# A change to a kernel

A Trainium2 kernel in Tile for eight cores. Each change is traced through the code before it is run; then its result is given, and at the end why.

## The inputs

From the reference program:

~~~python
kernel_name = 'mk_conv_seq_d2_conv_nchw512_80eca2'
~~~

The reference program's inputs, by name, type and shape, before any split over the cores:

~~~text
x: bfloat16 [8, 512, 32, 32]
L0_conv_Wq: bfloat16 [512, 512]
L0_conv_bq: bfloat16 [512]
L0_conv_Wk: bfloat16 [512, 512]
L0_conv_bk: bfloat16 [512]
L0_conv_Wv: bfloat16 [512, 512]
L0_conv_bv: bfloat16 [512]
L0_conv_Wo: bfloat16 [512, 512]
L0_conv_bo: bfloat16 [512]
L0_conv_gamma: bfloat16 [512]
L0_conv_beta: bfloat16 [512]
L1_conv_gamma: bfloat16 [512]
L1_conv_beta: bfloat16 [512]
L1_conv_w_qkv: bfloat16 [1536, 512]
L1_conv_b_qkv: bfloat16 [1536]
L1_conv_w_proj: bfloat16 [512, 512]
L1_conv_b_proj: bfloat16 [512]
~~~

## The kernel

This version passes the check below. Lines that stand in the diff are not repeated here, as marked.

~~~python
import contextlib
import concourse.bass as bass
import concourse.tile as tile
from concourse import mybir
from concourse.libnrt import PhysicalAddress, get_dma_mask_from_physical, logical_to_physical_core_id
from concourse.masks import make_identity
BF = mybir.dt.bfloat16
F32 = mybir.dt.float32
ALU = mybir.AluOpType
ACTF = mybir.ActivationFunctionType
AX = mybir.AxisListType
ET = mybir.EngineType
EPS = 1e-5
def input_shard_spec():
    return {"x": (("core_a", "core_b", "hbm"), None, None, None)}
def kernel(tc, ins, outs):
    nc = tc.nc
    out = outs[0]
    V, S, G, T = nc.vector, nc.scalar, nc.gpsimd, nc.tensor
    groups = [list(range(8))]
    with tc.sbuf_pool(name="const", bufs=1) as cp, tc.sbuf_pool(name="work", bufs=2) as wp:
        with tc.sbuf_pool(name="l0", bufs=1) as lp:
            xs = lp.tile([128, 4, 1024], BF, name="xs")
            xv = ins["x"][0].rearrange("(k p) h w -> p k (h w)", p=128)
            for k in range(4):
                (nc.sync if k % 2 == 0 else nc.scalar).dma_start(out=xs[:, k, :], in_=xv[:, k, :])
            wnat = {}
            for i, n in enumerate(("Wv", "Wq", "Wk", "Wo")):
                w = lp.tile([128, 4, 512], BF, name="n" + n)
# ... lines 30 to 67 stand in the diff
                            pattern=[[-16, 8], [0, 16]], channel_multiplier=1)
            G.affine_select(out=gavg[:], in_=gavg[:], compare_op=ALU.is_ge, fill=0.0, base=15,
                            pattern=[[16, 8], [0, 16]], channel_multiplier=-1)
# ... lines 71 to 87 stand in the diff
                if cnt[0] % 2:
                    V.tensor_copy(dst, src)
# ... lines 90 to 166 stand in the diff
                        evac(bsb[:, p, :], ps[:])
                        T.matmul(pc[:, p:p + 1], lhsT=mbd[:, p, :], rhs=colb("L0_conv_bk", p), start=True, stop=True)
                    V.tensor_copy(c1[:], pc[:, 0:4])
                    at = lp.tile([128, 4, 512], BF, name="at")
                    for o in range(4):
                        ps = pm.tile([128, 512], F32, name="ps")
                        for p in range(4):
                            T.matmul(ps[:], lhsT=bsb[:, p, o * 128:(o + 1) * 128], rhs=woT[:, p, :],
                                     start=p == 0, stop=p == 3)
                        V.tensor_tensor(out=at[:, o, :], in0=ps[:], in1=identp[:, 384 - 128 * o:896 - 128 * o], op=ALU.add)
                    for c in range(4):
                        for p in range(4):
                            T.matmul(pc[:, 4 + c:5 + c], lhsT=woT[:, p, c * 128:(c + 1) * 128], rhs=c1[:, p:p + 1],
# ... lines 180 to 186 stand in the diff
                            for k in range(4):
                                T.matmul(ps[:], lhsT=at[:, k, c * 128:(c + 1) * 128], rhs=xs[:, k, h * 512:(h + 1) * 512],
                                         start=k == 0, stop=k == 3)
# ... lines 190 to 245 stand in the diff
                            T.matmul(pcp[:, c:c + 1], lhsT=wpT[:, k, c * 128:(c + 1) * 128], rhs=colb("L1_conv_b_qkv", 8 + k),
                                     start=k == 0, stop=k == 3)
                    V.tensor_tensor(out=dz, in0=pcp[:, 0:4], in1=d_, op=ALU.add)
                    V.tensor_tensor(out=dz, in0=dz, in1=col("L1_conv_b_proj"), op=ALU.add)
                    zr = cp.tile([128, 4, 1024], F32, name="zr")
# ... lines 251 to 283 stand in the diff
                    T.matmul(ps[:], lhsT=xn[:, k, s * 128:(s + 1) * 128], rhs=wT[:, k, 1024:1536],
# ... lines 285 to 325 stand in the diff
                    dst = logical_to_physical_core_id(base, arm.node_id_4)
# ... lines 327 to 363 stand in the diff
~~~

## The check

Each version is built for the chip and then run in the instruction-level simulator with its race detector on. The run must end, and the outputs must be finite and agree with the reference within bounds. A version can fail by a data race, a semaphore race, a deadlock, NaN or inf, wrong values, a read of memory that it has not written, or a refusal by the build. The simulator fills memory that was never written with NaN and refuses most reads of bytes that still belong to an earlier tile. Tile gives a tile its slot at its first write; tiles of one tag take their slots in the order in which the code first writes them, while other ready work may be reordered; a deadlock over slots is found when the kernel is built.

## Change 1, to the kernel above

~~~diff
--- before.py
+++ after.py
@@ -30,38 +30,56 @@
                 (nc.sync if i % 2 == 0 else nc.scalar).dma_start(
                     out=w[:], in_=ins["L0_conv_" + n].rearrange("(k p) o -> p k o", p=128))
                 wnat[n] = w
-            vecs = [("L0_conv_bq", 4), ("L0_conv_bk", 4), ("L0_conv_gamma", 4), ("L0_conv_beta", 4),
+            ident = cp.tile([128, 128], BF, name="ident")
+            make_identity(nc, ident[:])
+            S.preload_act_table_set("natural_log_exp_and_others")
+            epst = cp.tile([128, 1], F32, name="epst")
+            V.memset(epst[:], EPS)
+            half = cp.tile([128, 4], F32, name="half")
+            V.memset(half[:], 0.5)
+            xT = lp.tile([128, 8, 514], BF, name="xT")
+            V.memset(xT[:, :, 0:2], 1.0)
+            xh = cp.tile([128, 4, 3], BF, name="xh")
+            V.memset(xh[:], 0.0)
+            lrow = lp.tile([128, 512], BF, name="lrow")
+            V.memset(lrow[:], 0.0)
+            rrow = lp.tile([128, 512], BF, name="rrow")
+            V.memset(rrow[:], 0.0)
+            rsc = cp.tile([128, 1], F32, name="rsc")
+            vecs = [("L0_conv_bk", 4), ("L0_conv_gamma", 4), ("L0_conv_beta", 4),
                     ("L1_conv_gamma", 4), ("L1_conv_beta", 4), ("L1_conv_b_proj", 4), ("L1_conv_b_qkv", 12)]
-            vrow = lp.tile([40, 128], BF, name="vrow")
+            bq2 = lp.tile([2, 512], BF, name="bq2")
+            V.memset(bq2[:], 0.0)
+            bv2 = lp.tile([2, 512], BF, name="bv2")
+            G.dma_start(out=bq2[1:2, :], in_=ins["L0_conv_bq"][:].unsqueeze(0))
+            G.dma_start(out=bv2[:], in_=ins["L0_conv_bv"][:].unsqueeze(0).to_broadcast([2, 512]))
+            vrow = lp.tile([36, 128], BF, name="vrow")
             vo = {}
             off = 0
             for n, c in vecs:
-                nc.gpsimd.dma_start(out=vrow[off:off + c, :], in_=ins[n].rearrange("(k p) -> k p", p=128))
+                G.dma_start(out=vrow[off:off + c, :], in_=ins[n].rearrange("(k p) -> k p", p=128))
                 vo[n] = off
                 off += c
-            bvb = lp.tile([128, 512], BF, name="bvb")
-            nc.gpsimd.dma_start(out=bvb[:], in_=ins["L0_conv_bv"][:].unsqueeze(0).to_broadcast([128, 512]))
             wq1 = lp.tile([128, 12, 512], BF, name="wq1")
             wqv = ins["L1_conv_w_qkv"].rearrange("(k p) o -> p k o", p=128)
             for i in range(3):
                 nc.sync.dma_start(out=wq1[:, 4 * i:4 * i + 4, :], in_=wqv[:, 4 * i:4 * i + 4, :])
             wp1 = lp.tile([128, 4, 512], BF, name="wp1")
             nc.scalar.dma_start(out=wp1[:], in_=ins["L1_conv_w_proj"].rearrange("(k p) o -> p k o", p=128))
-            ident = cp.tile([128, 128], BF, name="ident")
-            make_identity(nc, ident[:])
             identp = lp.tile([128, 896], BF, name="identp")
             G.memset(identp[:], 0.0)
             G.tensor_copy(identp[:, 384:512], ident[:])
-            ones = cp.tile([128, 1], BF, name="ones")
-            V.memset(ones[:], 1.0)
-            xT = lp.tile([128, 8, 514], BF, name="xT")
-            V.memset(xT[:, :, 512:514], 1.0)
-            mbd = lp.tile([128, 4, 128], BF, name="mbd")
-            V.memset(mbd[:], 0.0)
+            bmask = lp.tile([128, 2, 64], BF, name="bmask")
+            G.memset(bmask[:], 1.0)
+            G.affine_select(out=bmask[:], in_=bmask[:], compare_op=ALU.is_ge, fill=0.0, base=0,
+                            pattern=[[-64, 2], [0, 64]], channel_multiplier=1)
+            G.affine_select(out=bmask[:], in_=bmask[:], compare_op=ALU.is_ge, fill=0.0, base=63,
+                            pattern=[[64, 2], [0, 64]], channel_multiplier=-1)
+            G.memset(rsc[:], 1024.0)
+            G.affine_select(out=rsc[:], in_=rsc[:], compare_op=ALU.is_ge, fill=1.0, base=-1,
+                            pattern=[[0, 1]], channel_multiplier=1)
             vaug = cp.tile([128, 8, 8, 65], BF, name="vaug")
             G.memset(vaug[:, :, :, 64:65], 1.0)
-            mhalf = cp.tile([128, 4], F32, name="mhalf")
-            V.memset(mhalf[:], -0.5)
             gavg = cp.tile([128, 8, 16], F32, name="gavg")
             G.memset(gavg[:], 1.0 / 16.0)
             G.affine_select(out=gavg[:], in_=gavg[:], compare_op=ALU.is_ge, fill=0.0, base=0,
@@ -71,17 +89,19 @@
             y = cp.tile([128, 4, 1024], BF, name="y")
             wT = cp.tile([128, 4, 1536], BF, name="wT")
             wpT = cp.tile([128, 4, 512], BF, name="wpT")
-            vcol = cp.tile([128, 40], F32, name="vcol")
-            vcolb = cp.tile([128, 40], BF, name="vcolb")
-            mv = cp.tile([128, 4, 2], F32, name="mv")
-            snd = cp.tile([128, 4, 3], F32, name="snd")
-            every = cp.tile([128, 8, 12], F32, name="every")
+            vcol = cp.tile([128, 36], F32, name="vcol")
+            vcolb = cp.tile([128, 36], BF, name="vcolb")
+            every = cp.tile([128, 8, 48], F32, name="every")
+            st = cp.tile([128, 4, 2, 6], F32, name="st")
             def col(n, i=0, c=4):
                 o = vo[n] + i
                 return vcol[:, o:o + c]
             def colb(n, i=0, c=1):
                 o = vo[n] + i
                 return vcolb[:, o:o + c]
+            def rsqrt_eps(dst, var):
+                S.activation(out=dst, in_=var, func=ACTF.Ln, bias=epst[:])
+                S.activation(out=dst, in_=dst, func=ACTF.Exp, scale=-0.5)
             cnt = [0]
             def evac(dst, src):
                 cnt[0] += 1
@@ -90,77 +110,74 @@
                 else:
                     S.copy(dst, src)
             with tc.psum_pool(name="ptr", bufs=3) as ptr:
-                def transp(dst, src_fn, n=4, rows=128):
-                    pt = ptr.tile([128, 512], BF, name="pt")
+                def transp(dst, src_fn, n=4):
+                    pt = ptr.tile([128, 1024], BF, name="pt")
                     for i in range(n):
                         T.transpose(pt[:, i * 128:(i + 1) * 128], src_fn(i), ident[:])
                     evac(dst, pt[:, :n * 128])
+                wvT = lp.tile([128, 4, 512], BF, name="wvT")
+                wqT = lp.tile([128, 4, 512], BF, name="wqT")
+                woT = lp.tile([128, 4, 512], BF, name="woT")
+                gsb = lp.tile([128, 4, 512], BF, name="gsb")
                 with tc.psum_pool(name="pg", bufs=1) as pg:
-                    gps = [pg.tile([128, 513 - 128 * i if i else 512], F32, name=f"g{i}") for i in range(4)]
-                    xh0 = pg.tile([128, 1], F32, name="xh0")
-                    for j in range(8):
-                        transp(xT[:, j, 0:512], lambda i: xs[:, i, j * 128:(j + 1) * 128])
-                        for i in range(4):
-                            T.matmul(gps[i][:], lhsT=xT[:, j, i * 128:(i + 1) * 128],
-                                     rhs=xT[:, j, i * 128:(513 if i else 512)], start=j == 0, stop=j == 7)
-                        T.matmul(xh0[:], lhsT=xT[:, j, 0:128], rhs=xT[:, j, 512:513], start=j == 0, stop=j == 7)
-                    wvT = lp.tile([128, 4, 512], BF, name="wvT")
-                    wqT = lp.tile([128, 4, 512], BF, name="wqT")
-                    woT = lp.tile([128, 4, 512], BF, name="woT")
-                    gsb = lp.tile([128, 4, 512], BF, name="gsb")
-                    xh = cp.tile([128, 4], BF, name="xh")
-                    for i in range(4):
-                        evac(gsb[:, i, i * 128:512], gps[i][:, 0:512 - 128 * i])
-                    V.tensor_copy(xh[:, 0:1], xh0[:])
-                    for i in range(1, 4):
-                        V.tensor_copy(xh[:, i:i + 1], gps[i][:, 512 - 128 * i:513 - 128 * i])
-                    xhb = lp.tile([128, 4, 128], BF, name="xhb")
-                    for i in range(4):
-                        V.tensor_copy(xhb[:, i, :], xh[:, i:i + 1].to_broadcast([128, 128]))
+                    gps = [pg.tile([128, 129 + 128 * i if i < 3 else 512], F32, name=f"g{i}") for i in range(4)]
+                    xh3 = pg.tile([128, 1], F32, name="xh3")
+                    for i in range(4):
+                        pt = ptr.tile([128, 1024], BF, name="pt")
+                        for j in range(8):
+                            T.transpose(pt[:, j * 128:(j + 1) * 128], xs[:, i, j * 128:(j + 1) * 128], ident[:])
+                        for g in range(2):
+                            evac(xT[:, 4 * g:4 * g + 4, 2 + i * 128:130 + i * 128],
+                                 pt[:, 512 * g:512 * g + 512].rearrange("p (a b) -> p a b", a=4))
+                        for j in range(8):
+                            T.matmul(gps[i][:], lhsT=xT[:, j, 2 + i * 128:130 + i * 128],
+                                     rhs=xT[:, j, (2 if i == 3 else 1):130 + 128 * i], start=j == 0, stop=j == 7)
+                            if i == 3:
+                                T.matmul(xh3[:], lhsT=xT[:, j, 2 + i * 128:130 + i * 128], rhs=xT[:, j, 1:2],
+                                         start=j == 0, stop=j == 7)
+                        o = 0 if i == 3 else 1
+                        evac(gsb[:, i, 0:128 * (i + 1)], gps[i][:, o:o + 128 * (i + 1)])
+                        V.tensor_copy(xh[:, i, 1:2], xh3[:] if i == 3 else gps[i][:, 0:1])
                     for i in range(4):
                         transp(wvT[:, i, :], lambda e: wnat["Wv"][:, e, i * 128:(i + 1) * 128])
-                    for j in range(1, 4):
-                        transp(gsb[:, j, 0:j * 128], lambda i: gsb[:, i, j * 128:(j + 1) * 128], n=j)
                     for i in range(4):
                         transp(wqT[:, i, :], lambda e: wnat["Wq"][:, e, i * 128:(i + 1) * 128])
-                    pv = ptr.tile([128, 512], BF, name="pt")
-                    T.transpose(pv[:, 0:40], vrow[:], ident[0:40, 0:40])
-                    V.tensor_copy(vcol[:], pv[:, 0:40])
-                    V.tensor_copy(vcolb[:], pv[:, 0:40])
-                with tc.psum_pool(name="pm", bufs=3) as pm, tc.psum_pool(name="pm2", bufs=1) as pm2:
-                    t1 = lp.tile([128, 4, 4, 130], BF, name="t1")
-                    for k in range(4):
-                        V.tensor_copy(t1[:, k, :, 128:129], xh[:, k:k + 1].unsqueeze(1).to_broadcast([128, 4, 1]))
+                    for j in range(3):
+                        transp(gsb[:, j, (j + 1) * 128:512], lambda i: gsb[:, j + 1 + i, j * 128:(j + 1) * 128], n=3 - j)
+                    pv = ptr.tile([128, 1024], BF, name="pt")
+                    T.transpose(pv[:, 0:36], vrow[:], ident[0:36, 0:36])
+                    V.tensor_copy(vcol[:], pv[:, 0:36])
+                    V.tensor_copy(vcolb[:], pv[:, 0:36])
+                with tc.psum_pool(name="pm", bufs=4) as pm, tc.psum_pool(name="pm2", bufs=1) as pm2:
+                    t1 = lp.tile([128, 4, 512], BF, name="t1")
                     for o in range(4):
                         ps = pm.tile([128, 512], F32, name="ps")
                         for k in range(4):
                             T.matmul(ps[:], lhsT=gsb[:, k, o * 128:(o + 1) * 128], rhs=wvT[:, k, :],
                                      start=k == 0, stop=k == 3)
-                        evac(t1[:, o, :, 0:128], ps[:].rearrange("p (a b) -> p a b", a=4))
-                    vrb = lp.tile([128, 512], F32, name="vrb")
+                        evac(t1[:, o, :], ps[:])
                     ps = pm.tile([128, 512], F32, name="ps")
                     for k in range(4):
-                        T.matmul(ps[:], lhsT=xhb[:, k, :], rhs=wvT[:, k, :], start=k == 0, stop=k == 3)
-                    V.scalar_tensor_tensor(out=vrb[:], in0=bvb[:], scalar=1024.0, in1=ps[:], op0=ALU.mult, op1=ALU.add)
+                        T.matmul(ps[0:2, :], lhsT=xh[:, k, 1:3], rhs=wqT[:, k, :], start=k == 0, stop=k == 3)
+                    V.tensor_tensor(out=lrow[0:2, :], in0=ps[0:2, :], in1=bq2[:], op=ALU.add)
+                    ps = pm.tile([128, 512], F32, name="ps")
+                    for k in range(4):
+                        T.matmul(ps[0:2, :], lhsT=xh[:, k, 0:2], rhs=wvT[:, k, :], start=k == 0, stop=k == 3)
+                    V.scalar_tensor_tensor(out=rrow[0:2, :], in0=bv2[:], scalar=rsc[0:2, :], in1=ps[0:2, :],
+                                           op0=ALU.mult, op1=ALU.add)
+                    for i in range(4):
+                        transp(woT[:, i, :], lambda c: wnat["Wo"][:, c, i * 128:(i + 1) * 128])
                     bsb = lp.tile([128, 4, 512], BF, name="bsb")
                     c1 = cp.tile([128, 4], BF, name="c1")
+                    mbd = lp.tile([128, 4, 128], BF, name="mbd")
                     pc = pm2.tile([128, 8], F32, name="pc")
+                    psm = pm.tile([128, 512], F32, name="ps")
                     for p in range(4):
-                        ps = pm.tile([128, 512], F32, name="ps")
+                        q = slice(p * 128, (p + 1) * 128)
                         for k in range(4):
-                            T.matmul(ps[:, 0:129], lhsT=wqT[:, k, p * 128:(p + 1) * 128], rhs=t1[:, k, p, 0:129],
-                                     start=k == 0, stop=k == 3)
-                        tmp = wp.tile([128, 64], F32, name="mtmp")
-                        for r in range(2):
-                            q = slice(64 * r, 64 * r + 64)
-                            e = slice(p * 128 + 64 * r, p * 128 + 64 * r + 64)
-                            V.scalar_tensor_tensor(out=tmp[q, :], in0=bvb[q, e], scalar=ps[q, 128:129], in1=ps[q, q],
-                                                   op0=ALU.mult, op1=ALU.add)
-                            V.scalar_tensor_tensor(out=mbd[q, p, q], in0=vrb[q, e],
-                                                   scalar=vcol[q, vo["L0_conv_bq"] + p:vo["L0_conv_bq"] + p + 1],
-                                                   in1=tmp[q, :], op0=ALU.mult, op1=ALU.add)
-                    for i in range(4):
-                        transp(woT[:, i, :], lambda c: wnat["Wo"][:, c, i * 128:(i + 1) * 128])
+                            T.matmul(psm[:, q], lhsT=wqT[:, k, q], rhs=t1[:, k, q], start=k == 0, stop=False)
+                        T.matmul(psm[:, q], lhsT=lrow[:, q], rhs=rrow[:, q], start=False, stop=True)
+                        V.tensor_tensor(out=mbd[:, p, :], in0=psm[:, q], in1=bmask[:].rearrange("p a b -> p (a b)"), op=ALU.mult)
                     for p in range(4):
                         ps = pm.tile([128, 512], F32, name="ps")
                         T.matmul(ps[:], lhsT=mbd[:, p, :], rhs=wnat["Wk"][:, p, :], start=True, stop=True)
@@ -180,7 +197,6 @@
                                      start=p == 0, stop=p == 3)
                     cvec = cp.tile([128, 4], F32, name="cvec")
                     V.tensor_copy(cvec[:], pc[:, 4:8])
-                    st = cp.tile([128, 4, 2, 6], F32, name="st")
                     for c in range(4):
                         for h in range(2):
                             ps = pm.tile([128, 512], F32, name="ps")
@@ -190,56 +206,63 @@
                             V.bn_stats(out=st[:, c, h, :], in_=ps[:])
                             S.activation(out=y[:, c, h * 512:(h + 1) * 512], in_=ps[:], func=ACTF.Identity,
                                          bias=cvec[:, c:c + 1])
-                        V.bn_aggr(out=mv[:, c, :], in_=st[:, c, :, :].rearrange("p a b -> p (a b)"))
-                    V.tensor_tensor(out=mv[:, :, 0], in0=mv[:, :, 0], in1=cvec[:], op=ALU.add)
-                    V.memset(snd[:, :, 0], 1024.0)
-                    V.tensor_copy(snd[:, :, 1], mv[:, :, 0])
-                    V.tensor_scalar(out=snd[:, :, 2], in0=mv[:, :, 1], scalar1=1024.0, scalar2=None, op0=ALU.mult)
+                        stm = st[:, c, :, :].rearrange("p a (b e) -> p (a b) e", b=2)[:, :, 1]
+                        V.tensor_scalar(out=stm, in0=stm, scalar1=cvec[:, c:c + 1], scalar2=None, op0=ALU.add)
                     with tc.collective(replica_groups=groups, shared_outs=[every[:]], sems=1) as cc:
                         (recv,) = cc.sems
-                        inc = cc.remote_dma_broadcast_einops(every[:], snd[:].rearrange("p a b -> p (a b)"),
+                        inc = cc.remote_dma_broadcast_einops(every[:], st[:].rearrange("p a b c -> p (a b c)"),
                                                              remote_sem=recv, repeat="R p f -> S p R f")
                         cc.wait_inc(recv, inc, acquire=[every[:]])
+                    mv = cp.tile([128, 4, 2], F32, name="mv")
+                    for c in range(4):
+                        V.bn_aggr(out=mv[:, c, :], in_=st[:, c, :, :].rearrange("p a b -> p (a b)"))
+                    md = cp.tile([128, 2, 4], F32, name="md")
+                    G.tensor_tensor(out=md[:, 1, :], in0=mv[:, :, 1], in1=half[:], op=ALU.pow)
                     for i in range(4):
                         for g in range(3):
                             transp(wT[:, i, g * 512:(g + 1) * 512], lambda e: wq1[:, 4 * g + e, i * 128:(i + 1) * 128])
                     for i in range(4):
                         transp(wpT[:, i, :], lambda e: wp1[:, e, i * 128:(i + 1) * 128])
                     gmv = cp.tile([128, 4, 2], F32, name="gmv")
+                    ev = every[:].rearrange("p r (c f) -> p r c f", c=4)
                     for c in range(4):
-                        V.bn_aggr(out=gmv[:, c, :], in_=every[:, :, 3 * c:3 * c + 3])
-                    sm = cp.tile([128, 16, 4], F32, name="sm")
-                    veps, rstd, a_, d_, mE, t0, s_, t_, gv, grs, s1, dz = (sm[:, i, :] for i in range(12))
-                    mz2 = cp.tile([128, 2, 4], F32, name="mz2")
-                    V.tensor_scalar(out=veps, in0=gmv[:, :, 1], scalar1=EPS, scalar2=None, op0=ALU.add)
-                    G.tensor_tensor(out=rstd, in0=veps, in1=mhalf[:], op=ALU.pow)
+                        V.bn_aggr(out=gmv[:, c, :], in_=ev[:, :, c, :])
+                    sm = cp.tile([128, 8, 4], F32, name="sm")
+                    rstd, a_, d_, t0, gv, grs, t_, dz = (sm[:, i, :] for i in range(8))
+                    rsqrt_eps(rstd, gmv[:, :, 1])
+                    V.tensor_tensor(out=md[:, 0, :], in0=mv[:, :, 0], in1=gmv[:, :, 0], op=ALU.subtract)
                     V.tensor_tensor(out=a_, in0=rstd, in1=col("L0_conv_gamma"), op=ALU.mult)
+                    pr = cp.tile([128, 2, 4], F32, name="pr")
+                    mz = cp.tile([128, 3, 4], F32, name="mz")
+                    V.tensor_tensor(out=pr[:], in0=md[:], in1=a_.unsqueeze(1).to_broadcast([128, 2, 4]), op=ALU.mult)
+                    V.tensor_tensor(out=pr[:, 0, :], in0=pr[:, 0, :], in1=col("L0_conv_beta"), op=ALU.add)
+                    V.tensor_tensor(out=mz[:, 1:3, :], in0=pr[:], in1=pr[:], op=ALU.mult)
+                    pgn = pm2.tile([128, 8], F32, name="pc")
+                    ga = gavg[:].rearrange("p a b -> p (a b)")
+                    T.matmul(pgn[:, 0:4], lhsT=ga, rhs=pr[:, 0, :], start=True, stop=True)
+                    T.matmul(pgn[:, 4:8], lhsT=ga, rhs=mz[:, 1, :], start=True, stop=False)
+                    T.matmul(pgn[:, 4:8], lhsT=ga, rhs=mz[:, 2, :], start=False, stop=True)
+                    sd = cp.tile([128, 2, 4], F32, name="sd")
                     V.tensor_tensor(out=t0, in0=gmv[:, :, 0], in1=a_, op=ALU.mult)
                     V.tensor_tensor(out=d_, in0=col("L0_conv_beta"), in1=t0, op=ALU.subtract)
-                    V.tensor_tensor(out=t0, in0=mv[:, :, 0], in1=a_, op=ALU.mult)
-                    V.tensor_tensor(out=mz2[:, 0, :], in0=t0, in1=d_, op=ALU.add)
-                    V.tensor_tensor(out=t0, in0=a_, in1=a_, op=ALU.mult)
-                    V.tensor_tensor(out=t0, in0=t0, in1=mv[:, :, 1], op=ALU.mult)
-                    V.tensor_tensor(out=mE, in0=mz2[:, 0, :], in1=mz2[:, 0, :], op=ALU.mult)
-                    V.tensor_tensor(out=mz2[:, 1, :], in0=t0, in1=mE, op=ALU.add)
-                    pgn = pm2.tile([128, 8], F32, name="pc")
-                    T.matmul(pgn[:], lhsT=gavg[:].rearrange("p a b -> p (a b)"), rhs=mz2[:].rearrange("p a b -> p (a b)"),
-                             start=True, stop=True)
-                    gs = cp.tile([128, 2, 4], F32, name="gs")
-                    V.tensor_copy(gs[:].rearrange("p a b -> p (a b)"), pgn[:])
-                    V.tensor_tensor(out=gv, in0=gs[:, 0, :], in1=gs[:, 0, :], op=ALU.mult)
-                    V.tensor_tensor(out=gv, in0=gs[:, 1, :], in1=gv, op=ALU.subtract)
-                    V.tensor_scalar(out=gv, in0=gv, scalar1=0.0, scalar2=EPS, op0=ALU.max, op1=ALU.add)
-                    G.tensor_tensor(out=grs, in0=gv, in1=mhalf[:], op=ALU.pow)
-                    V.tensor_tensor(out=s1, in0=grs, in1=col("L1_conv_gamma"), op=ALU.mult)
-                    V.tensor_tensor(out=s_, in0=s1, in1=a_, op=ALU.mult)
-                    V.tensor_tensor(out=t0, in0=d_, in1=gs[:, 0, :], op=ALU.subtract)
-                    V.tensor_tensor(out=t0, in0=t0, in1=s1, op=ALU.mult)
-                    V.tensor_tensor(out=t_, in0=t0, in1=col("L1_conv_beta"), op=ALU.add)
+                    V.tensor_tensor(out=sd[:, 0, :], in0=a_, in1=col("L1_conv_gamma"), op=ALU.mult)
+                    gm = cp.tile([128, 4], F32, name="gm")
+                    V.tensor_copy(gm[:], pgn[:, 0:4])
+                    V.tensor_tensor(out=t0, in0=gm[:], in1=gm[:], op=ALU.mult)
+                    V.tensor_tensor(out=gv, in0=pgn[:, 4:8], in1=t0, op=ALU.subtract)
+                    V.tensor_scalar(out=gv, in0=gv, scalar1=0.0, scalar2=None, op0=ALU.max)
+                    rsqrt_eps(grs, gv)
+                    V.tensor_tensor(out=sd[:, 1, :], in0=d_, in1=gm[:], op=ALU.subtract)
+                    V.tensor_tensor(out=sd[:, 1, :], in0=sd[:, 1, :], in1=col("L1_conv_gamma"), op=ALU.mult)
+                    V.tensor_tensor(out=sd[:], in0=sd[:], in1=grs.unsqueeze(1).to_broadcast([128, 2, 4]), op=ALU.mult)
+                    V.tensor_tensor(out=t_, in0=sd[:, 1, :], in1=col("L1_conv_beta"), op=ALU.add)
                     xn = cp.tile([128, 4, 1024], BF, name="xn")
-                    for k in range(4):
-                        V.tensor_scalar(out=xn[:, k, :], in0=y[:, k, :], scalar1=s_[:, k:k + 1], scalar2=t_[:, k:k + 1],
-                                        op0=ALU.mult, op1=ALU.add)
+                    for h in range(2):
+                        hs = slice(h * 512, (h + 1) * 512)
+                        S.activation(out=xn[:, 3, hs], in_=y[:, 3, hs], func=ACTF.Identity, scale=sd[:, 0, 3:4], bias=t_[:, 3:4])
+                        for k in range(3):
+                            V.tensor_scalar(out=xn[:, k, hs], in0=y[:, k, hs], scalar1=sd[:, 0, k:k + 1], scalar2=t_[:, k:k + 1],
+                                            op0=ALU.mult, op1=ALU.add)
                     pcp = pm2.tile([128, 8], F32, name="pc")
                     for c in range(4):
                         for k in range(4):
@@ -251,33 +274,26 @@
                     for k in range(4):
                         G.tensor_scalar(out=zr[:, k, :], in0=y[:, k, :], scalar1=a_[:, k:k + 1], scalar2=dz[:, k:k + 1],
                                         op0=ALU.mult, op1=ALU.add)
+        chunks = [(0, 512), (512, 256), (768, 256)]
         qsb = cp.tile([128, 4, 1024], BF, name="qsb")
         ksb = cp.tile([128, 4, 1024], BF, name="ksb")
-        aT = cp.tile([128, 2, 4, 512], BF, name="aT")
-        a_sb = cp.tile([128, 2, 4, 512], BF, name="a_sb")
-        o_sb = cp.tile([128, 2, 4, 512], BF, name="o_sb")
-        ov = out.rearrange("b (k p) h w -> k p b (h w)", p=128)
-        with tc.psum_pool(name="psS", bufs=2) as psS, tc.psum_pool(name="psA", bufs=2) as psA, \
-                tc.psum_pool(name="psM", bufs=2) as psM, tc.sbuf_pool(name="pp", bufs=2, reuse_waits="tile") as ppool, tc.sbuf_pool(name="l1", bufs=1, reuse_waits="tile") as l1, \
-                contextlib.ExitStack() as es:
-            rcv = l1.tile([128, 2, 4, 7, 512], BF, name="rcv")
+        aT = cp.tile([128, 4, 1024], BF, name="aT")
+        a_sb = cp.tile([128, 8, 512], BF, name="a_sb")
+        o_sb = cp.tile([128, 8, 512], BF, name="o_sb")
+        ov = out.rearrange("b (k p) h w -> p b k (h w)", p=128)
+        with tc.psum_pool(name="psS", bufs=3) as psS, tc.psum_pool(name="psM", bufs=2) as psM, \
+                tc.sbuf_pool(name="pp", bufs=2, reuse_waits="tile") as ppool, \
+                tc.sbuf_pool(name="l1", bufs=1, reuse_waits="tile") as l1, contextlib.ExitStack() as es:
+            rcv = l1.tile([128, 8, 7, 512], BF, name="rcv")
             cc = es.enter_context(tc.collective(replica_groups=groups, shared_outs=[rcv[:]], sems=8))
-            def q_group(p, h):
+            def qk_group(w, p, h):
                 ps = psM.tile([128, 512], F32, name="ps")
                 for k in range(4):
-                    T.matmul(ps[:], lhsT=wT[:, k, p * 128:(p + 1) * 128], rhs=xn[:, k, h * 512:(h + 1) * 512],
-                             start=k == 0, stop=k == 3)
-                o = vo["L1_conv_b_qkv"] + p
-                V.tensor_scalar(out=qsb[:, p, h * 512:(h + 1) * 512], in0=ps[:], scalar1=vcol[:, o:o + 1], scalar2=None,
-                                op0=ALU.add)
-            def k_group(p, h):
-                ps = psM.tile([128, 512], F32, name="ps")
-                for k in range(4):
-                    T.matmul(ps[:], lhsT=wT[:, k, 512 + p * 128:512 + (p + 1) * 128], rhs=xn[:, k, h * 512:(h + 1) * 512],
-                             start=k == 0, stop=k == 3)
-                o = vo["L1_conv_b_qkv"] + 4 + p
-                V.tensor_scalar(out=ksb[:, p, h * 512:(h + 1) * 512], in0=ps[:], scalar1=vcol[:, o:o + 1], scalar2=None,
-                                op0=ALU.add)
+                    T.matmul(ps[:], lhsT=wT[:, k, 512 * w + p * 128:512 * w + (p + 1) * 128],
+                             rhs=xn[:, k, h * 512:(h + 1) * 512], start=k == 0, stop=k == 3)
+                o = vo["L1_conv_b_qkv"] + 4 * w + p
+                V.tensor_scalar(out=(qsb, ksb)[w][:, p, h * 512:(h + 1) * 512], in0=ps[:], scalar1=vcol[:, o:o + 1],
+                                scalar2=None, op0=ALU.add)
             def v_group(s):
                 ps = psM.tile([128, 512], F32, name="ps")
                 for k in range(4):
@@ -285,41 +301,63 @@
                              start=k == 0, stop=k == 3)
                 V.tensor_copy(vaug[:, s, :, 0:64], ps[:].rearrange("p (a b) -> p a b", a=8))
             P = {}
-            def s_step(p, h, s):
-                if (p, h) not in P:
-                    P[p, h] = ppool.tile([128, 8, 2, 512], BF, name="P")
-                ps = psS.tile([128, 2, 512], F32, name="s")
-                for r in range(2):
-                    q = slice(64 * r, 64 * r + 64)
-                    T.matmul(ps[:, r, :], lhsT=ksb[q, p, s * 128:(s + 1) * 128], rhs=qsb[q, p, h * 512:(h + 1) * 512],
-                             start=True, stop=True)
-                S.activation(out=P[p, h][:, s, :, :], in_=ps[:], func=ACTF.Exp, scale=0.125)
+            def s_batch(p, ch, b):
+                t0_, n = chunks[ch]
+                m = 512 // n
+                if (p, ch) not in P:
+                    P[p, ch] = ppool.tile([128, 8, 2, 512], BF, name="P")
+                slots = []
+                for i in range(2):
+                    s0 = (2 * b + i) * m
+                    ps = psS.tile([128, 2, 512], F32, name="s")
+                    for j in range(m):
+                        for r in range(2):
+                            q = slice(64 * r, 64 * r + 64)
+                            T.matmul(ps[:, r, j * n:(j + 1) * n], lhsT=ksb[q, p, (s0 + j) * 128:(s0 + j + 1) * 128],
+                                     rhs=qsb[q, p, t0_:t0_ + n], start=True, stop=True)
+                    slots.append((s0, ps))
+                for s0, ps in slots:
+                    S.activation(out=P[p, ch][:, s0:s0 + m, :, 0:n].rearrange("p s r n -> p r s n"),
+                                 in_=ps[:].rearrange("p r (s n) -> p r s n", n=n), func=ACTF.Exp, scale=0.125)
             av = {}
-            def av_group(p, h, g):
-                r, tt = g // 4, g % 4
+            def av_group(p, ch, g):
+                t0_, n = chunks[ch]
+                m = n // 128
+                r, tt = g // m, g % m
                 if tt == 0:
-                    av[r] = psA.tile([128, 4, 65], F32, name="av")
+                    av[r] = psM.tile([128, 512], F32, name="ps")
+                a = av[r][:, 0:m * 65].rearrange("p (t c) -> p t c", c=65)
                 for s in range(8):
-                    T.matmul(av[r][:, tt, :], lhsT=P[p, h][:, s, r, tt * 128:(tt + 1) * 128],
+                    T.matmul(a[:, tt, :], lhsT=P[p, ch][:, s, r, tt * 128:(tt + 1) * 128],
                              rhs=vaug[:, s, 2 * p + r, :], start=s == 0, stop=s == 7)
-                if tt == 3:
+                if tt == m - 1:
                     rc = wp.tile([128, 4, 1], F32, name="rc")
-                    V.reciprocal(rc[:], av[r][:, :, 64:65])
-                    V.tensor_tensor(out=a_sb[:, h, :, (2 * p + r) * 64:(2 * p + r + 1) * 64], in0=av[r][:, :, 0:64],
-                                    in1=rc[:].to_broadcast([128, 4, 64]), op=ALU.mult)
-            def at_group(h, k):
-                pt = psM.tile([128, 512], BF, name="ps")
-                for t in range(4):
-                    T.transpose(pt[:, t * 128:(t + 1) * 128], a_sb[:, h, t, k * 128:(k + 1) * 128], ident[:])
-                V.tensor_copy(aT[:, h, k, :], pt[:])
-            def proj_group(h, c):
+                    V.reciprocal(rc[:, 0:m, :], a[:, :, 64:65])
+                    V.tensor_tensor(out=a_sb[:, t0_ // 128:t0_ // 128 + m, (2 * p + r) * 64:(2 * p + r + 1) * 64],
+                                    in0=a[:, :, 0:64], in1=rc[:, 0:m, :].to_broadcast([128, m, 64]), op=ALU.mult)
+            def at_group(ch, k):
+                t0_, n = chunks[ch]
+                pt = psM.tile([128, 1024], BF, name="ps")
+                for t in range(n // 128):
+                    T.transpose(pt[:, t * 128:(t + 1) * 128], a_sb[:, t0_ // 128 + t, k * 128:(k + 1) * 128], ident[:])
+                V.tensor_copy(aT[:, k, t0_:t0_ + n], pt[:, 0:n])
+            def piece(ch, i):
+                return (i, [i]) if ch == 0 else (2 + 2 * ch + i, [2 * i, 2 * i + 1])
+            def proj_group(ch, i):
+                t0_, n = chunks[ch]
+                pi, cs = piece(ch, i)
                 ps = psM.tile([128, 512], F32, name="ps")
-                for k in range(4):
-                    T.matmul(ps[:], lhsT=wpT[:, k, c * 128:(c + 1) * 128], rhs=aT[:, h, k, :], start=k == 0, stop=k == 3)
-                V.tensor_tensor(out=o_sb[:, h, c, :], in0=ps[:], in1=zr[:, c, h * 512:(h + 1) * 512], op=ALU.add)
-                send(h, c)
-            def send(h, c):
-                sem = cc.sems[h * 4 + c]
+                for j, c in enumerate(cs):
+                    for k in range(4):
+                        T.matmul(ps[:, j * n:(j + 1) * n], lhsT=wpT[:, k, c * 128:(c + 1) * 128], rhs=aT[:, k, t0_:t0_ + n],
+                                 start=k == 0, stop=k == 3)
+                V.tensor_tensor(out=o_sb[:, pi, :].rearrange("p (c t) -> p c t", t=n), in0=ps[:].rearrange("p (c t) -> p c t", t=n),
+                                in1=zr[:, cs[0]:cs[-1] + 1, t0_:t0_ + n], op=ALU.add)
+                send(ch, i)
+            def send(ch, i):
+                t0_, n = chunks[ch]
+                pi, cs = piece(ch, i)
+                sem = cc.sems[pi]
                 for arm in tc.SwitchCoreId([ET.Pool, ET.SP], n=128):
                     me = arm.logical % 8
                     base = arm.logical - me
@@ -327,37 +365,53 @@
                     if me:
                         pa = PhysicalAddress.from_phys(dst)
                         mask = get_dma_mask_from_physical(arm.pa.phys, dst)
-                        cc.remote_dma(rcv[:, h, c, me - 1, :], o_sb[:, h, c, :], remote_sem=sem, pid=pa.pnc,
+                        cc.remote_dma(rcv[:, pi, me - 1, :], o_sb[:, pi, :], remote_sem=sem, pid=pa.pnc,
                                       routing_id=pa.rid, dma_engine_mask=mask)
                     else:
                         inc = sum(bin(get_dma_mask_from_physical(
                             logical_to_physical_core_id(base + r, arm.node_id_4), dst)).count("1") for r in range(1, 8))
-                        nc.sync.dma_start(out=ov[c, :, 0, h * 512:(h + 1) * 512], in_=o_sb[:, h, c, :])
-                        if (h, c) == (0, 0):
+                        for j, c in enumerate(cs):
+                            nc.sync.dma_start(out=ov[:, 0, c, t0_:t0_ + n], in_=o_sb[:, pi, j * n:(j + 1) * n])
+                        if pi == 0:
                             cc.wait_entry_barrier(synchronizes=[rcv[:]])
-                        cc.wait_inc(sem, inc, acquire=[rcv[:, h, c, :, :]])
-                        nc.sync.dma_start(out=ov[c, :, 1:8, h * 512:(h + 1) * 512], in_=rcv[:, h, c, :, :])
-            units = [(0, 0), (0, 1), (1, 0), (1, 1), (2, 0), (3, 0), (2, 1), (3, 1)]
-            fill = {i: [] for i in range(10)}
-            q_group(0, 0); k_group(0, 0); k_group(0, 1)
-            fill[0] = [lambda s=s: v_group(s) for s in range(8)] + [lambda: q_group(0, 1)]
-            fill[1] = [lambda: q_group(1, 0), lambda: k_group(1, 0), lambda: k_group(1, 1), lambda: q_group(1, 1)]
-            fill[2] = [lambda: q_group(2, 0), lambda: k_group(2, 0), lambda: k_group(2, 1), lambda: q_group(2, 1)]
-            fill[3] = [lambda: q_group(3, 0), lambda: k_group(3, 0), lambda: k_group(3, 1), lambda: q_group(3, 1)]
-            fill[7] = [lambda k=k: at_group(0, k) for k in range(4)] + [lambda c=c: proj_group(0, c) for c in range(4)]
-            for u, (p, h) in enumerate(units):
+                        cc.wait_inc(sem, inc, acquire=[rcv[:, pi, :, :]])
+                        for j, c in enumerate(cs):
+                            nc.sync.dma_start(out=ov[:, 1:8, c, t0_:t0_ + n], in_=rcv[:, pi, :, j * n:(j + 1) * n])
+            def q(p, h):
+                return lambda: qk_group(0, p, h)
+            def kk(p, h):
+                return lambda: qk_group(1, p, h)
+            units = [(p, ch) for ch in range(3) for p in range(4)]
+            fill = {i: [] for i in range(12)}
+            q(0, 0)(); kk(0, 0)(); kk(0, 1)()
+            fill[0] = [lambda s=s: v_group(s) for s in range(8)] + [q(1, 0), kk(1, 0)]
+            fill[1] = [kk(1, 1), q(2, 0), kk(2, 0), kk(2, 1)]
+            fill[2] = [q(3, 0), kk(3, 0), kk(3, 1)]
+            fill[3] = [q(0, 1), q(1, 1)]
+            fill[4] = [q(2, 1)]
+            fill[5] = [q(3, 1), lambda: at_group(0, 0), lambda: at_group(0, 1)]
+            fill[6] = [lambda: at_group(0, 2), lambda: at_group(0, 3), lambda: proj_group(0, 0)]
+            fill[7] = [lambda: proj_group(0, 1), lambda: proj_group(0, 2)]
+            fill[8] = [lambda: proj_group(0, 3)]
+            fill[9] = [lambda k=k: at_group(1, k) for k in range(4)]
+            fill[10] = [lambda: proj_group(1, 0)]
+            fill[11] = [lambda: proj_group(1, 1)] + [lambda k=k: at_group(2, k) for k in range(3)]
+            for u, (p, ch) in enumerate(units):
                 fl = fill[u]
                 done = 0
-                for s in range(8):
-                    s_step(p, h, s)
-                    while done < len(fl) * (s + 1) // 8:
+                nb = 4 if ch == 0 else 2
+                for b in range(nb):
+                    s_batch(p, ch, b)
+                    if u:
+                        pu = units[u - 1]
+                        ng = 2 * chunks[pu[1]][1] // 128
+                        for g in range(ng * b // nb, ng * (b + 1) // nb):
+                            av_group(*pu, g)
+                    while done < len(fl) * (b + 1) // nb:
                         fl[done]()
                         done += 1
-                    if u:
-                        av_group(*units[u - 1], s)
-            for g in range(8):
-                av_group(*units[7], g)
-            for k in range(4):
-                at_group(1, k)
-            for c in range(4):
-                proj_group(1, c)
+            for g in range(4):
+                av_group(*units[11], g)
+            at_group(2, 3)
+            for i in range(2):
+                proj_group(2, i)
~~~

### Trace

1. Hunks in order.
 - Setup: `ident` moves up. New `epst`, `half`, `xh` [128,4,3], `lrow`, `rrow`, `rsc`, `bq2`, `bv2` and `bmask`. `bvb`, `ones` and `mhalf` go. `vrow`/`vcol` shrink to 36, the ones in `xT` move to columns 0:2, and `every` grows to [128,8,48].
 - Gram and M: `pt` becomes [128,1024] BF, the lower triangle replaces the upper, the biases become a rank-2 matmul, and `pm` gets 4 buffers.
 - Statistics: raw `st` is broadcast; `rsqrt_eps` is added; the `sm` algebra is rewritten.
 - Attention: three `chunks`; `psS` has 3 buffers; `psA` is folded into `psM`; pieces are indexed by `pi`; the schedule is new.

2. PSUM banks. A [128,1024] BF tile is 2048 bytes, one bank. First phase: `ptr` 3 + g0..g3 + `xh3` = 8. Second: 3 + `pm` 4 + `pm2` 1 = 8. Attention: `psS` 3 × 2 banks + `psM` 2 = 8. Each sum is exactly the eight banks.

3. Gram shapes. i=0: rhs `1:130` is 129 columns into g0 [128,129]. i=2: `1:386` is 385 = 129+256. i=3: `2:514` is 512, and `xh3` takes `1:2`. Does a matmul read an unwritten block of `xT`? For i the rhs ends at column 130+128i, which block i's evacuation has just written; column 1 is covered by `V.memset(xT[:, :, 0:2], 1.0)`. For i=0..2 column 0 of `gps[i]` is the channel sum, and o=1 skips it. The mirror for j=0 fills 128:512 from row blocks 1, 2, 3, column block 0; j=2 fills 384:512 from block 3. Together they cover `gsb`.

4. Rank-2 bias. `xh` is [0, sum, 0]. `xh[:, k, 1:3]` gives Wq·sum in row 0 and zero in row 1; with `bq2` (zero, bq) `lrow` is (Wq·sum, bq). `xh[:, k, 0:2]` gives (0, Wv·sum). Is `rsc` the right way round? p−1 ≥ 0 keeps 1024, otherwise 1.0, so row 0 is 1 and row 1 is 1024; `rrow` is (bv, 1024·bv + Wv·sum). The product is Wq·sum·bvᵀ + bq·(1024·bv + Wv·sum)ᵀ, the sum the removed lines made. Rows 2..127 of both are zero from the memsets. `bq2` is memset before its row-1 DMA, and Tile orders the overlap.

5. `psm` holds four column groups in one bank. The Trainium skill's PSUM page says a first matmul clears bits over the whole bank, not data. Group p ends (`stop=True`) before p+1 starts, so p=0's finished columns stay. The Vector read of `psm[:, q]` meets PE writes of the next columns in that bank; Tile serialises same-bank pairs of two engines in one tensor. `bmask` keeps 64a ≤ p ≤ 64a+63, the two diagonal blocks; `mbd` is wholly written. Each Vector instruction here has one PSUM input.

6. Names and `vcol`. The `vecs` add up to 4·3 + 4·3 + 12 = 36. bq is no longer looked up in `vcol`; bk, both gammas and betas, b_proj and b_qkv are present. `woT`, `wqT`, `wvT` and `gsb` are created before use.

7. Statistics. `st[:, c]` seen as four triples has index 1 as mean, consistent with the removed `snd` layout (count, mean, count × variance). Adding `cvec` shifts only means. 4·2·6 = 48 matches `every`, and `ev[:, :, c, :]` is [128,8,12]. `mv` is aggregated from the same `st` after the send; both only read.

8. Algebra. `md` = (m − gm, std); times `a_`, plus beta on row 0, it gives z's mean and deviation. Their squares go through `gavg` into `pgn[:, 4:8]`. The second start clears bits for `pgn[:, 0:4]`, already complete. `mz[:, 0, :]` is never written; is it read? Only slices 1 and 2 are. `gv` is clamped at 0 and Ln gets `bias=epst[:]`, so its argument is at least 1e-5: no infinity. `sd` row 0 = a·γ1·grs, row 1 = (d − gm)·γ1·grs, then plus beta, equal to the removed `s_`, `t_`. `sm` has eight slots for eight names. `pcp` takes the single `pc` slot after `gm` and `gv` have read `pgn`.

9. Score batches. For n=512, m=1: s0 = 2b+i, four batches give 0..7. For n=256, m=2: two batches give s0 = 0,2,4,6 with pairs. The two r use different PE row tiles; `ps[:, r, ...]` puts r=0 and r=1 in separate banks, so no bank mixes row tiles. Each unit writes all of `P[..., 0:n]`, and `av_group` reads tt < n/128 only. `P` has two slots: unit u's tile takes that of u−2, whose reads were issued in unit u−1. Three score slots: batch 1's second tile waits only for batch 0's activation.

10. Can `psM` lock up, now that av shares it? In units 1 to 3, batch 0 issues g=0,1 and leaves av[0] open; then at most one fill runs, and g=2,3 closes it. Unit 4 issues four groups per batch, closing av each time; later units issue two with m=2, closing too. At most one other tile is therefore between an open av and its close: two slots suffice, even in strict rotation.

11. Is every read traced after its write?
 - Unit 1 needs `kk(1, 1)` at s=4 (batch 2); it is issued after batch 0.
 - Units 2 and 3 have theirs from fill[1] and fill[2], complete at 4·len//4.
 - Units 4 to 7 need q(p,1): fill[3] gives p=0,1 and fill[4] p=2; fill[5], p=3.
 - `at_group(0, k)` begins in unit 5; the last chunk-0 av ran in unit 4. Projection follows all four transposes in unit 6.
 - Chunk 1's av ends in unit 8; `at_group(1, k)` is in unit 9.
 - Unit 11: after batch 0 `proj_group(1, 1)` and `at_group(2, 0)`; after batch 1 `at_group(2, 1)` and `(2, 2)`, behind unit 10's last av. The tail does p=3, then `at_group(2, 3)`, then projections.

12. Sends. `piece` gives pi 0..3, then 4,5, then 6,7: eight semaphores, each used once. `o_sb[:, pi, :]` is 512 wide, 1×512 or 2×256. Slot me−1 maps to output batch me; `[128,7,n]` matches on both sides. The barrier condition `pi == 0` is the first piece sent, and `acquire` covers the slice read.

13. Space and operands. `rcv`, `P`, `aT`, `a_sb` and `o_sb` keep their byte sizes; the rest trades about evenly, `every` growing 1152 bytes. `xT` from column 1 starts 2-byte aligned, enough for bf16 by the SBUF page. The `vrow` DMAs stay on the GpSimd queue. The Trainium skill names `natural_log_exp_and_others` as holding exp and ln; whether the preload call exists under that name is not settled by the printed lines.

14. Weighing. No fault was found. The riskiest new access is the shared `psM` ring with an open av tile; it is closed by `range(ng * b // nb, ng * (b + 1) // nb)` together with fills of at most one per batch while av is open. Remaining doubt lies in the builder's acceptance of the new calls and in bf16 rounding of `lrow`/`rrow`. The forecast is a pass.

Verdict before the run: it passes the check (chance of passing: 83 in 100).

### Result

The version passed the check.

## Why change 1 passed

A near version read memory that it had not written, or went out of bounds:

~~~text
concourse.bass_interp.WorkerFailure: Worker process crashed during simulation: 1 (exit code 1), 2 (exit code 1), 3 (exit code 1), 4 (exit code 1), 5 (exit code 1), 6 (exit code 1), 7 (exit code 1), 8 (exit code 1)
Worker 1 raised RuntimeError: Attempt to read data for sbuf tensor vaug_165 (id: 26) accessed memory that's partially uninitialized
(The other workers' errors are in this exception's `raised`, and on stderr.)
~~~

From that version to this one:

~~~diff
--- before.py
+++ after.py
@@ -385,6 +385,6 @@
             fill = {i: [] for i in range(12)}
             q(0, 0)(); kk(0, 0)(); kk(0, 1)()
-            fill[0] = [lambda s=s: v_group(s) for s in range(6)] + [q(1, 0), kk(1, 0), kk(1, 1)]
-            fill[1] = [lambda s=s: v_group(s) for s in range(6, 8)] + [q(2, 0), kk(2, 0), kk(2, 1)]
+            fill[0] = [lambda s=s: v_group(s) for s in range(8)] + [q(1, 0), kk(1, 0)]
+            fill[1] = [kk(1, 1), q(2, 0), kk(2, 0), kk(2, 1)]
             fill[2] = [q(3, 0), kk(3, 0), kk(3, 1)]
             fill[3] = [q(0, 1), q(1, 1)]
~~~

The easiest place to break was the fill schedule, which decides whether `vaug` is written before it is read. In unit 1, batch 0, `av_group(*pu, g)` runs for g=0,1 before any of that unit's fills. Each call loops `for s in range(8)` and reads `vaug[:, s, 2 * p + r, :]`, so all eight `v_group` calls must already be issued.

The line `fill[0] = [lambda s=s: v_group(s) for s in range(8)] + [q(1, 0), kk(1, 0)]` ensures this. Its ten entries reach 2, 5, 7 and 10 issued after unit 0's four batches.

The near version left `v_group(6)` and `v_group(7)` to `fill[1]`. Its five entries issue one after batch 0, already behind g=0,1. The message, "vaug_165 ... partially uninitialized", fits: the memset fills only column 64 and columns 0:64 of s=6,7 are empty. The read is likely the s=6 matmul of the first group.

Moving `kk(1, 1)` to `fill[1]` is safe: it is issued after batch 0, and unit 1 first needs s=4 in batch 2.

The rule comes from the code's issue order and the message: a read issued ahead of its write has nothing to wait for.

On a chip. No chip run of this version is shown, and a pass in the simulator leaves that open.

The trace in hindsight. The forecast was right. Step 11 came nearest to deciding the case: it set fills against reads and placed `kk(1, 1)` correctly. It asked "Is every read traced after its write?" but never tested `vaug`, the buffer the near version broke; the count 2, 5, 7, 10 was missing. Step 14 instead named the `psM` ring as riskiest.

Recounted and sound: eight banks in each phase, 36 vector rows, 1152 bytes of growth in `every`, and one fill per batch at most in units 1 to 3.

The pass settles the doubts of steps 13 and 14: the build accepts the preload call, and the bf16 `lrow` and `rrow` stay within bounds. No second fault was named.

To carry over. When work is rescheduled through fill lists, for each buffer read over its whole range (here `vaug` over eight s) count how many producers are issued before the first consumer, using the batch formula and the order of calls inside a batch.
